# A change to a kernel

A Trainium2 kernel in raw Bass. Each change is traced through the code before it is run; then its result is given, and at the end why.

## The inputs

The reference program's inputs, by name, type and shape:

~~~text
x: float32 [8, 128, 512]
itok_B_0_7: int32 [8]
condB_scale: float32 [8]
itok_Bx4096x4096_0_255: int32 [8, 512, 512]
condB_wscale: float32 [8]
itok_Bx4096_0_255: int32 [8, 512]
condB_bscale: float32 [8]
_lenS: int32 [8]
L0_cond_W: float32 [512, 512]
L0_cond_Wr: float32 [8, 512]
L0_cond_A: float32 [8, 16, 512]
L0_cond_B: float32 [8, 512, 16]
L1_cond_weight: float32 [512, 512]
L1_cond_bias: float32 [512]
~~~

## The kernel

This version passes the check below.

~~~python
import concourse.bass as bass
from concourse import mybir
from contextlib import ExitStack
P = 128
BATCH = 8
SEQ = 128
D = 512
E = 8
R = 16
NW = 8
TOP_K = 2
LANG_BIAS = 5.0
SCALING = 2.0
KC = D // P
TOK = BATCH * SEQ
HALVES = 2
TH = TOK // HALVES
TILES = TOK // P
TPH = TILES // HALVES
ER = E * R
AG = ER + E
PAIRS = KC // 2
PD = 2 * D
QUADS = NW // 2
WQ_PIECES = PAIRS * QUADS
WQ_SLOTS = 6
WARM = 11
def cond_resid_kernel(nc, xw_t, x1_t, agbe_t, w1_t, wq_t, small_f, small_i, out_t):
    fp32 = mybir.dt.float32
    f32r = mybir.dt.float32r
    bf16 = mybir.dt.bfloat16
    i32 = mybir.dt.int32
    u32 = mybir.dt.uint32
    ALU = mybir.AluOpType
    ACT = mybir.ActivationFunctionType
    AX = mybir.AxisListType
    ctx = ExitStack()
    with ctx:
        def sb(name, shape, dt=fp32):
            return ctx.enter_context(nc.sbuf_tensor(name, shape, dt))
        def sem(name):
            return ctx.enter_context(nc.semaphore(name))
        xw = sb("xw", [P, KC, 2, D])
        x1 = sb("x1", [P, KC, TH])
        agbe = sb("agbe", [P, KC * AG + D])
        ag = agbe[:, 0:KC * AG].rearrange("p (k c) -> p k c", k=KC)
        be = agbe[:, KC * AG:KC * AG + D]
        act_hi = sb("act_hi", [P, 3, KC, TH], f32r)
        act_lo = sb("act_lo", [P, 3, KC, TH], f32r)
        Y_SLOT = [2, 0]
        w0_hi = sb("w0_hi", [P, KC, D], f32r)
        w0_lo = sb("w0_lo", [P, KC, D], f32r)
        ag_hl = sb("ag_hl", [P, KC, 2, AG], f32r)
        be_hi = sb("be_hi", [P, D], f32r)
        be_lo = sb("be_lo", [P, D], f32r)
        w1 = sb("w1", [P, PAIRS, PD])
        w1_hi = sb("w1_hi", [P, PAIRS, PD], f32r)
        w1_lo = sb("w1_lo", [P, PAIRS, PD], f32r)
        wq = sb("wq", [P, WQ_SLOTS, 2, PD], i32)
        hx = sb("hx", [P, TILES, 2, AG])
        hg = sb("hg", [P, TILES, ER])
        hgT_hi = sb("hgT_hi", [P, HALVES, TH], f32r)
        hgT_lo = sb("hgT_lo", [P, HALVES, TH], f32r)
        sf = sb("sf", [P, 3 * NW + KC])
        scale, wscale, bscale = (sf[:, i * NW:(i + 1) * NW] for i in range(3))
        bias_o = sf[:, 3 * NW:3 * NW + KC]
        si = sb("si", [P, 2 * NW + KC * NW], i32)
        expert = si[:, 0:NW]
        sif = sb("sif", [P, 2 * NW + KC * NW])
        wcoef = sb("wcoef", [P, NW])
        bcoef = sb("bcoef", [P, NW])
        slen = sb("slen", [P, NW])
        shift = slen[:, 0:1]
        bprod = sb("bprod", [P, KC, NW])
        bsum = sb("bsum", [P, KC])
        b1 = sb("b1", [P, KC])
        lane = sb("lane", [P, TOP_K, E])
        lbias = sb("lbias", [P, TILES, E])
        lg0 = sb("lg0", [P, TILES, E])
        lg = sb("lg", [P, TILES, E])
        top = sb("top", [P, TILES, 8])
        topi = sb("topi", [P, TILES, 8], u32)
        gap = sb("gap", [P, TILES])
        wts = sb("wts", [P, TILES, TOP_K])
        hot = sb("hot", [P, TILES, TOP_K, E])
        gates = sb("gates", [P, TILES, E])
        ident = sb("ident", [P, P])
        ones = nc.const_aps.tensor(1.0, [P, TH], bf16)
        tab = sb("tab", [P, 1])
        bank = [ctx.enter_context(nc.psum_tensor(f"bank{i}", [P, TH], fp32)) for i in range(8)]
        L0_BANK = [[0, 1, 2, 3], [4, 5, 6, 0]]
        H_BANK = [4 + n % 4 for n in range(TILES)]
        T_BANK = 7
        L1_BANK = [[1, 2, 3, 7], [4, 5, 6]]
        LAST_BANK = [0, 1]
        LAST_PIECE = HALVES * KC - 1
        OUT_PIECES = [(n // KC, n % KC, slice(0, TH)) for n in range(LAST_PIECE)]
        OUT_PIECES += [(HALVES - 1, KC - 1, slice(c, c + TH // 2)) for c in (0, TH // 2)]
        w0k0_in = sem("w0k0_in")
        x0k0_in = sem("x0k0_in")
        xw_in = [sem(f"xw_in{k}") for k in range(KC)]
        agbe_in = sem("agbe_in")
        x1_in = [sem(f"x1_in{j}") for j in range(2)]
        w1_in = sem("w1_in")
        wq_in = [sem(f"wq_in{j}") for j in range(WQ_PIECES)]
        sf_in = sem("sf_in")
        si_in = sem("si_in")
        out_stored = sem("out_stored")
        x_hi = sem("x_hi")
        sif_s = sem("sif_s")
        w0_hi_s = sem("w0_hi_s")
        ag_hi_s = sem("ag_hi_s")
        be_hi_s = sem("be_hi_s")
        w1_shifted = sem("w1_shifted")
        w1_hi_s = sem("w1_hi_s")
        hx_out = sem("hx_out")
        wts_s = sem("wts_s")
        hgT_hi_s = sem("hgT_hi_s")
        y_hi = sem("y_hi")
        out_s = sem("out_s")
        w0_first_hi = sem("w0_first_hi")
        w0_diag = sem("w0_diag")
        w0_lo_s = sem("w0_lo_s")
        x_lo = sem("x_lo")
        ag_lo_s = sem("ag_lo_s")
        be_lo_s = sem("be_lo_s")
        lg_s = sem("lg_s")
        gap_s = sem("gap_s")
        hg_s = sem("hg_s")
        hgT_lo_s = sem("hgT_lo_s")
        y_lo = sem("y_lo")
        dw = [sem(f"dw{k}") for k in range(KC)]
        w1_lo1_s = sem("w1_lo1_s")
        dve_step = sem("dve_step")
        lane_s = sem("lane_s")
        ident0 = sem("ident0")
        ident_s = sem("ident_s")
        wcoef_s = sem("wcoef_s")
        shift_s = sem("shift_s")
        b1_s = sem("b1_s")
        hsum_s = sem("hsum_s")
        ident1_s = sem("ident1_s")
        pool_step = sem("pool_step")
        w1_lo0_s = sem("w1_lo0_s")
        tile_mm = sem("tile_mm")
        l0_mm = sem("l0_mm")
        hgT_mm = sem("hgT_mm")
        l1_mm = sem("l1_mm")
        def x_of(h, k):
            return xw[:, k, 1, :] if h == 0 else x1[:, k, :]
        block = ctx.enter_context(nc.Block())
        @block.sync
        def _(sp):
            def load_wq(j):
                if j >= WQ_SLOTS:
                    for k in range(2):
                        sp.wait_ge(dw[k], 2 * (j - WQ_SLOTS + 1))
                q, d = j // QUADS, 2 * (j % QUADS)
                sp.dma_start(wq[:, j % WQ_SLOTS, :, :], wq_t[:, q, d:d + 2, :]).then_inc(wq_in[j], 16)
            sp.dma_start(xw[:, 0, 1, :], xw_t[:, 0, 1, :]).then_inc(x0k0_in, 16)
            for k in range(1, KC):
                sp.dma_start(xw[:, k, :, :], xw_t[:, k, :, :]).then_inc(xw_in[k], 16)
            sp.dma_start(agbe[:, :], agbe_t).then_inc(agbe_in, 16)
            sp.dma_start(sf[:, :], small_f).then_inc(sf_in, 16)
            sp.dma_start(si[:, :], small_i).then_inc(si_in, 16)
            for j in range(2):
                sp.dma_start(x1[:, 2 * j:2 * j + 2, :], x1_t[:, 2 * j:2 * j + 2, :]).then_inc(x1_in[j], 16)
            sp.dma_start(w1[:, :, :], w1_t).then_inc(w1_in, 16)
            for j in range(WQ_PIECES):
                load_wq(j)
            for n, (h, o, c) in enumerate(OUT_PIECES):
                sp.wait_ge(out_s, n + 1)
                sp.dma_start(out_t[:, h, o, c], xw[:, o, h, c]).then_inc(out_stored, 16)
            sp.wait_ge(out_stored, 16 * len(OUT_PIECES))
        @block.gpsimd
        def _(pool):
            steps = [0]
            def link(ins):
                steps[0] += 1
                ins.then_inc(pool_step, 1)
                pool.wait_ge(pool_step, steps[0])
            def constants():
                pool.wait_ge(sf_in, 16)
                nc.gpsimd.tensor_tensor(wcoef[:, :], scale, wscale, ALU.mult).then_inc(wcoef_s, 1)
                nc.gpsimd.tensor_tensor(bcoef[:, :], scale, bscale, ALU.mult)
                pool.wait_ge(sif_s, 1)
                link(nc.gpsimd.tensor_tensor(slen[:, :], scale, sif[:, NW:2 * NW], ALU.mult))
                n = NW // 2
                while n:
                    ins = nc.gpsimd.tensor_tensor(slen[:, 0:n], slen[:, 0:n], slen[:, n:2 * n], ALU.add)
                    link(ins) if n > 1 else ins.then_inc(shift_s, 1)
                    n //= 2
                link(nc.gpsimd.tensor_tensor(bprod[:, :, :], bcoef[:, :].unsqueeze(1).to_broadcast([P, KC, NW]),
                                             sif[:, 2 * NW:].rearrange("p (k i) -> p k i", k=KC), ALU.mult))
                n = NW // 2
                while n:
                    link(nc.gpsimd.tensor_tensor(bprod[:, :, 0:n], bprod[:, :, 0:n], bprod[:, :, n:2 * n], ALU.add))
                    n //= 2
                link(nc.gpsimd.tensor_tensor(bsum[:, :], bprod[:, :, 0:1].rearrange("p k i -> p (k i)"), bias_o, ALU.add))
                nc.gpsimd.tensor_tensor(b1[:, :], bsum[:, :], shift.to_broadcast([P, KC]), ALU.add).then_inc(b1_s, 1)
            nc.gpsimd.memset(ident[:, :], 0.0).then_inc(ident0, 1)
            nc.gpsimd.iota(lane[:, :, :], pattern=[[0, TOP_K], [1, E]], base=0, channel_multiplier=0,
                           allow_small_or_imprecise_dtypes=True).then_inc(lane_s, 1)
            pool.wait_ge(ident0, 1)
            nc.gpsimd.affine_select(out=ident[:, :], in_=ident[:, :], compare_op=ALU.not_equal, fill=1.0,
                                    base=0, pattern=[[-1, P]], channel_multiplier=1).then_inc(ident_s, 1)
            pool.wait_ge(lane_s, 1)
            constants()
            pool.wait_ge(lg_s, 1)
            for n in range(0, TILES, 2):
                nc.gpsimd.tensor_tensor(hg[:, n:n + 2, :], hx[:, n:n + 2, 0, 0:ER], hx[:, n:n + 2, 1, 0:ER],
                                        ALU.add).then_inc(hsum_s, 1)
            for k in range(2):
                c = slice(k * D, (k + 1) * D)
                pool.wait_ge(w1_hi_s, k + 1)
                nc.gpsimd.tensor_tensor(w1_lo[:, 0, c], w1[:, 0, c], w1_hi[:, 0, c].bitcast(fp32),
                                        ALU.subtract).then_inc(w1_lo0_s, 1)
            pool.wait_ge(dw[2], 3)
            pool.wait_ge(dw[3], 1)
            for k in range(2, KC):
                c = (k % 2) * D + k * P
                nc.gpsimd.tensor_tensor(w1[:, 1, c:c + P], w1[:, 1, c:c + P], ident[:, :],
                                        ALU.add).then_inc(ident1_s, 1)
        @block.scalar
        def _(act):
            act.dma_start(xw[:, 0, 0, :], xw_t[:, 0, 0, :]).then_inc(w0k0_in, 16)
            nc.scalar.activation(tab[:, :], ones[:, 0:1], ACT.Sigmoid)
            def split_x(h, k):
                nc.scalar.copy(act_hi[:, h, k, :], x_of(h, k)).then_inc(x_hi, 1)
            def evacuate(n):
                act.wait_ge(tile_mm, n + 1)
                nc.scalar.copy(hx[:, n, :, :],
                               bank[H_BANK[n]][:, 0:2 * AG].rearrange("p (t c) -> p t c", t=2)).then_inc(hx_out, 1)
            def split_hgT(h):
                act.wait_ge(hgT_mm, h + 1)
                nc.scalar.copy(hgT_hi[:, h, :], bank[T_BANK][:, :]).then_inc(hgT_hi_s, 1)
            def split_y(n):
                h, m = n // KC, n % KC
                act.wait_ge(l0_mm, n + 1)
                nc.scalar.copy(act_hi[:, Y_SLOT[h], m, :], bank[L0_BANK[h][m]][:, :]).then_inc(y_hi, 1)
            def split_w1(k):
                act.wait_ge(dw[k], NW)
                nc.scalar.copy(w1_hi[:, k // 2, (k % 2) * D:(k % 2 + 1) * D],
                               w1[:, k // 2, (k % 2) * D:(k % 2 + 1) * D]).then_inc(w1_hi_s, 1)
            act.wait_ge(x0k0_in, 16)
            split_x(0, 0)
            for k in range(1, KC):
                act.wait_ge(xw_in[k], 16)
                split_x(0, k)
                act.wait_ge(w0_diag, k + 1)
                nc.scalar.copy(w0_hi[:, k, :], xw[:, k, 0, :]).then_inc(w0_hi_s, 1)
            act.wait_ge(agbe_in, 16)
            nc.scalar.copy(ag_hl[:, :, 0, :], ag).then_inc(ag_hi_s, 1)
            act.wait_ge(si_in, 16)
            nc.scalar.copy(sif[:, :], si[:, :]).then_inc(sif_s, 1)
            for k in range(KC):
                act.wait_ge(x1_in[k // 2], 16)
                split_x(1, k)
            nc.scalar.copy(be_hi[:, :], be).then_inc(be_hi_s, 1)
            act.wait_ge(w1_in, 16)
            act.wait_ge(shift_s, 1)
            for q in range(PAIRS):
                nc.scalar.activation(w1[:, q, :], w1[:, q, :], ACT.Identity,
                                     bias=shift).then_inc(w1_shifted, 1)
            for n in range(TILES):
                evacuate(n)
            act.wait_ge(gap_s, 1)
            for j, sign in ((0, -1.0), (1, 1.0)):
                nc.scalar.activation(wts[:, :, j], gap[:, :], ACT.Sigmoid, scale=sign).then_inc(wts_s, 1)
            split_hgT(0)
            split_y(0)
            split_w1(0)
            split_y(1)
            split_w1(1)
            split_y(2)
            split_y(3)
            split_hgT(1)
            for n in range(KC, 2 * KC):
                split_y(n)
            split_w1(2)
            split_w1(3)
            act.wait_ge(b1_s, 1)
            for n, (h, o, c) in enumerate(OUT_PIECES):
                act.wait_ge(l1_mm, n + 1)
                b = L1_BANK[h][o] if n < LAST_PIECE else LAST_BANK[n - LAST_PIECE]
                nc.scalar.activation(xw[:, o, h, c], bank[b][:, 0:c.stop - c.start], ACT.Identity,
                                     bias=b1[:, o:o + 1]).then_inc(out_s, 1)
        @block.vector
        def _(dve):
            steps = [0]
            def link(ins):
                steps[0] += 1
                ins.then_inc(dve_step, 1)
                dve.wait_ge(dve_step, steps[0])
            def x_low(h, k):
                dve.wait_ge(x_hi, KC * h + k + 1)
                nc.vector.tensor_tensor(act_lo[:, h, k, :], x_of(h, k), act_hi[:, h, k, :].bitcast(fp32),
                                        ALU.subtract).then_inc(x_lo, 1)
            def w0_low(k):
                nc.vector.tensor_tensor(w0_lo[:, k, :], xw[:, k, 0, :], w0_hi[:, k, :].bitcast(fp32),
                                        ALU.subtract).then_inc(w0_lo_s, 1)
            def w0_identity(k):
                dg = xw[:, k, 0, k * P:(k + 1) * P]
                nc.vector.tensor_tensor(dg, dg, ident[:, :], ALU.add).then_inc(w0_diag, 1)
            def w0_rows(k):
                dve.wait_ge(xw_in[k], 16)
                w0_identity(k)
                x_low(0, k)
                dve.wait_ge(w0_hi_s, k + 1)
                w0_low(k)
            def language_bias():
                dve.wait_ge(si_in, 16)
                dve.wait_ge(lane_s, 1)
                link(nc.vector.tensor_tensor(lbias[:, :, :], lane[:, 0, :].unsqueeze(1).to_broadcast([P, TILES, E]),
                                             expert.unsqueeze(2).to_broadcast([P, TILES, E]), ALU.is_equal))
                link(nc.vector.tensor_scalar(lbias[:, :, :], lbias[:, :, :], LANG_BIAS, None, ALU.mult))
            def add_identity0():
                dve.wait_ge(w1_shifted, 1)
                for j in range(2):
                    c = j * D + j * P
                    last = nc.vector.tensor_tensor(w1[:, 0, c:c + P], w1[:, 0, c:c + P], ident[:, :], ALU.add)
                link(last)
            def add_delta(k, i):
                q, j = k // 2, (k // 2) * QUADS + i // 2
                c = slice((k % 2) * D, (k % 2 + 1) * D)
                dve.wait_ge(wq_in[j], 16)
                if i:
                    dve.wait_ge(dw[k], i)
                nc.vector.scalar_tensor_tensor(w1[:, q, c], wq[:, j % WQ_SLOTS, i % 2, c], wcoef[:, i:i + 1],
                                               w1[:, q, c], ALU.mult, ALU.add).then_inc(dw[k], 1)
            def add_pair(q, i):
                add_delta(2 * q, i)
                add_delta(2 * q + 1, i)
            def route():
                dve.wait_ge(hx_out, TILES)
                link(nc.vector.tensor_tensor(lg0[:, :, :], hx[:, :, 0, ER:AG], hx[:, :, 1, ER:AG], ALU.add))
                nc.vector.tensor_tensor(lg[:, :, :], lg0[:, :, :], lbias[:, :, :], ALU.add).then_inc(lg_s, 1)
                dve.wait_ge(lg_s, 1)
                for n in range(TILES):
                    last = nc.vector.max(top[:, n, :], lg[:, n, :])
                link(last)
                nc.vector.tensor_tensor(gap[:, :], top[:, :, 1], top[:, :, 0], ALU.subtract).then_inc(gap_s, 1)
                for n in range(TILES):
                    last = nc.vector.max_index(topi[:, n, :], top[:, n, :], lg[:, n, :])
                link(last)
                link(nc.vector.tensor_tensor(
                    hot[:, :, :, :], lane[:, :, :].unsqueeze(1).to_broadcast([P, TILES, TOP_K, E]),
                    topi[:, :, 0:TOP_K].unsqueeze(3).to_broadcast([P, TILES, TOP_K, E]), ALU.is_equal))
                dve.wait_ge(wts_s, TOP_K)
                link(nc.vector.scalar_tensor_tensor(
                    hot[:, :, :, :].rearrange("p t j e -> p (t j) e"),
                    hot[:, :, :, :].rearrange("p t j e -> p (t j) e"), SCALING,
                    wts[:, :, :].rearrange("p t j -> p (t j)").unsqueeze(2).to_broadcast([P, TILES * TOP_K, E]),
                    ALU.mult, ALU.mult))
                link(nc.vector.tensor_tensor(gates[:, :, :], hot[:, :, 0, :], hot[:, :, 1, :], ALU.add))
                for h in range(HALVES):
                    dve.wait_ge(hsum_s, 2 * (h + 1))
                    gate(h)
            def gate(h):
                ts = slice(h * TPH, (h + 1) * TPH)
                h4 = hg[:, ts, :].rearrange("p t (e r) -> p t e r", e=E)
                nc.vector.tensor_tensor(h4, h4, gates[:, ts, :].unsqueeze(3).to_broadcast([P, TPH, E, R]),
                                        ALU.mult).then_inc(hg_s, 1)
            def hgT_low(h):
                dve.wait_ge(hgT_hi_s, h + 1)
                nc.vector.tensor_tensor(hgT_lo[:, h, :], bank[T_BANK][:, :], hgT_hi[:, h, :].bitcast(fp32),
                                        ALU.subtract).then_inc(hgT_lo_s, 1)
            def y_low(n):
                h, m = n // KC, n % KC
                dve.wait_ge(y_hi, n + 1)
                nc.vector.tensor_tensor(act_lo[:, Y_SLOT[h], m, :], bank[L0_BANK[h][m]][:, :],
                                        act_hi[:, Y_SLOT[h], m, :].bitcast(fp32), ALU.subtract).then_inc(y_lo, 1)
            def w1_low(k):
                q, c = k // 2, slice((k % 2) * D, (k % 2 + 1) * D)
                dve.wait_ge(w1_hi_s, k + 1)
                nc.vector.tensor_tensor(w1_lo[:, q, c], w1[:, q, c], w1_hi[:, q, c].bitcast(fp32),
                                        ALU.subtract).then_inc(w1_lo1_s, 1)
            dve.wait_ge(w0k0_in, 16)
            nc.vector.tensor_copy(w0_hi[:, 0, P:D], xw[:, 0, 0, P:D]).then_inc(w0_first_hi, 1)
            dve.wait_ge(ident_s, 1)
            w0_identity(0)
            dve.wait_ge(w0_diag, 1)
            nc.vector.tensor_copy(w0_hi[:, 0, 0:P], xw[:, 0, 0, 0:P]).then_inc(w0_hi_s, 1)
            dve.wait_ge(w0_first_hi, 1)
            dve.wait_ge(w0_hi_s, 1)
            w0_low(0)
            x_low(0, 0)
            w0_rows(1)
            w0_rows(2)
            w0_rows(3)
            dve.wait_ge(ag_hi_s, 1)
            nc.vector.tensor_tensor(ag_hl[:, :, 1, :], ag, ag_hl[:, :, 0, :].bitcast(fp32),
                                    ALU.subtract).then_inc(ag_lo_s, 1)
            for k in range(KC):
                x_low(1, k)
            dve.wait_ge(be_hi_s, 1)
            nc.vector.tensor_tensor(be_lo[:, :], be, be_hi[:, :].bitcast(fp32), ALU.subtract).then_inc(be_lo_s, 1)
            language_bias()
            add_identity0()
            dve.wait_ge(wcoef_s, 1)
            for i in range(3):
                add_pair(0, i)
            route()
            for i in range(3, 6):
                add_pair(0, i)
            hgT_low(0)
            for i in range(6, NW):
                add_pair(0, i)
            for n in range(KC):
                y_low(n)
            hgT_low(1)
            dve.wait_ge(w1_shifted, PAIRS)
            add_delta(2, 0)
            add_delta(2, 1)
            add_delta(3, 0)
            add_delta(2, 2)
            for n in range(KC, 2 * KC):
                y_low(n)
            dve.wait_ge(ident1_s, 2)
            for i in range(1, NW - 2):
                add_delta(3, i)
                add_delta(2, i + 2)
            add_delta(3, NW - 2)
            w1_low(2)
            add_delta(3, NW - 1)
            w1_low(3)
        @block.tensor
        def _(pe):
            def mm3(dst, w_hi, w_lo, a_hi, a_lo, first, last):
                nc.tensor.matmul(dst, w_hi, a_hi, start=first, stop=False)
                nc.tensor.matmul(dst, w_hi, a_lo, start=False, stop=False)
                return nc.tensor.matmul(dst, w_lo, a_hi, start=False, stop=last)
            def l0_step(h, m, k):
                mm3(bank[L0_BANK[h][m]][:, :], w0_hi[:, k, m * P:(m + 1) * P], w0_lo[:, k, m * P:(m + 1) * P],
                    act_hi[:, h, k, :], act_lo[:, h, k, :], k == 0, False)
            def l0_rows(k):
                pe.wait_ge(w0_lo_s, k + 1)
                pe.wait_ge(x_lo, k + 1)
                for m in range(KC):
                    l0_step(0, m, k)
            def lora_step(h, m):
                mm3(bank[L0_BANK[h][m]][:, :], be_hi[:, m * P:(m + 1) * P], be_lo[:, m * P:(m + 1) * P],
                    hgT_hi[:, h, :], hgT_lo[:, h, :], False, True).then_inc(l0_mm, 1)
            def experts(n):
                if n >= 4:
                    pe.wait_ge(hx_out, n - 3)
                h, c = n // TPH, (n % TPH) * P
                for k in range(KC):
                    nc.tensor.matmul(bank[H_BANK[n]][:, 0:2 * AG], act_hi[:, h, k, c:c + P],
                                     ag_hl[:, k, :, :].rearrange("p t c -> p (t c)"), start=k == 0, stop=False)
                    last = nc.tensor.matmul(bank[H_BANK[n]][:, 0:AG], act_lo[:, h, k, c:c + P],
                                            ag_hl[:, k, 0, :], start=False, stop=k == KC - 1)
                last.then_inc(tile_mm, 1)
            def transpose_hg(h):
                pe.wait_ge(hg_s, h + 1)
                for j in range(TPH):
                    last = nc.tensor.transpose(bank[T_BANK][:, j * P:(j + 1) * P], hg[:, h * TPH + j, :], ident[:, :])
                last.then_inc(hgT_mm, 1)
            def l1_step(b, h, o, k, c=slice(0, TH)):
                s, w = Y_SLOT[h], (k % 2) * D + o * P
                return mm3(bank[b][:, 0:c.stop - c.start], w1_hi[:, k // 2, w:w + P], w1_lo[:, k // 2, w:w + P],
                           act_hi[:, s, k, c], act_lo[:, s, k, c], k == 0, k == KC - 1)
            for _ in range(WARM):
                nc.tensor.matmul(bank[T_BANK][:, :], ones[:, 0:P], ones, start=True, stop=True)
            pe.wait_ge(w0_first_hi, 1)
            pe.wait_ge(x_hi, 1)
            for m in list(range(1, KC)) + [0]:
                if m == 0:
                    pe.wait_ge(w0_hi_s, 1)
                nc.tensor.matmul(bank[L0_BANK[0][m]][:, :], w0_hi[:, 0, m * P:(m + 1) * P], act_hi[:, 0, 0, :],
                                 start=True, stop=False)
            pe.wait_ge(w0_lo_s, 1)
            for m in range(KC):
                nc.tensor.matmul(bank[L0_BANK[0][m]][:, :], w0_lo[:, 0, m * P:(m + 1) * P], act_hi[:, 0, 0, :],
                                 start=False, stop=False)
            pe.wait_ge(x_lo, 1)
            for m in range(KC):
                nc.tensor.matmul(bank[L0_BANK[0][m]][:, :], w0_hi[:, 0, m * P:(m + 1) * P], act_lo[:, 0, 0, :],
                                 start=False, stop=False)
            l0_rows(1)
            l0_rows(2)
            pe.wait_ge(ag_lo_s, 1)
            pe.wait_ge(x_lo, KC)
            for n in range(TPH):
                experts(n)
            pe.wait_ge(x_lo, 2 * KC)
            for n in range(TPH, TILES):
                experts(n)
            l0_rows(3)
            pe.wait_ge(hx_out, 5)
            for k in range(KC):
                l0_step(1, 0, k)
            pe.wait_ge(hx_out, 6)
            for k in range(KC):
                l0_step(1, 1, k)
            pe.wait_ge(hx_out, 7)
            for k in range(2):
                l0_step(1, 2, k)
            pe.wait_ge(hx_out, TILES)
            pe.wait_ge(ident_s, 1)
            transpose_hg(0)
            for k in range(2, KC):
                l0_step(1, 2, k)
            pe.wait_ge(be_lo_s, 1)
            pe.wait_ge(hgT_lo_s, 1)
            for m in range(KC):
                lora_step(0, m)
            transpose_hg(1)
            pe.wait_ge(y_lo, 1)
            for k in range(KC):
                l0_step(1, KC - 1, k)
            pe.wait_ge(hgT_lo_s, 2)
            for m in range(KC):
                lora_step(1, m)
            pe.wait_ge(y_lo, KC)
            for k in range(2):
                pe.wait_ge(w1_lo0_s, k + 1)
                for o in range(KC):
                    l1_step(L1_BANK[0][o], 0, o, k)
            for o in range(KC - 1):
                pe.wait_ge(y_lo, KC + max(o + 1, 2))
                for k in range(2):
                    l1_step(L1_BANK[1][o], 1, o, k)
            pe.wait_ge(y_lo, 2 * KC)
            for k in range(2):
                l1_step(LAST_BANK[0], 1, KC - 1, k, OUT_PIECES[LAST_PIECE][2])
            pe.wait_ge(w1_lo1_s, 1)
            for o in range(KC):
                l1_step(L1_BANK[0][o], 0, o, 2)
            pe.wait_ge(w1_lo1_s, 2)
            for o in range(KC):
                l1_step(L1_BANK[0][o], 0, o, 3).then_inc(l1_mm, 1)
            for o in range(KC - 1):
                l1_step(L1_BANK[1][o], 1, o, 2)
                l1_step(L1_BANK[1][o], 1, o, 3).then_inc(l1_mm, 1)
            pe.wait_ge(out_s, 1)
            for n in range(2):
                for k in range(2 if n == 0 else 0, KC):
                    last = l1_step(LAST_BANK[n], 1, KC - 1, k, OUT_PIECES[LAST_PIECE + n][2])
                last.then_inc(l1_mm, 1)
def kernel(x, itok_B_0_7, condB_scale, itok_Bx4096x4096_0_255, condB_wscale, itok_Bx4096_0_255, condB_bscale,
           _lenS, L0_cond_W, L0_cond_Wr, L0_cond_A, L0_cond_B, L1_cond_weight, L1_cond_bias):
    import numpy as np
    import concourse.bacc as bacc
    from concourse import mybir as mb
    from concourse.bass_utils import run_bass_kernel_spmd
    def rows_on_partitions(m):
        return np.asarray(m).reshape(KC, P, -1).transpose(1, 0, 2)
    def every_partition(v):
        return np.broadcast_to(np.asarray(v), (P, NW))
    x = np.asarray(x).reshape(HALVES, TH, KC, P).transpose(3, 0, 2, 1)
    ag = np.concatenate([np.asarray(L0_cond_A).reshape(ER, D), np.asarray(L0_cond_Wr)], axis=0)
    be = np.asarray(L0_cond_B).transpose(0, 2, 1).reshape(ER, D)
    wq = np.asarray(itok_Bx4096x4096_0_255)
    arrays = {
        "xw_t": np.stack([rows_on_partitions(np.asarray(L0_cond_W).T), x[:, 0]], axis=2),
        "x1_t": x[:, 1],
        "agbe_t": np.concatenate([rows_on_partitions(ag.T).reshape(P, KC * AG), be], axis=1),
        "w1_t": rows_on_partitions(np.asarray(L1_cond_weight).T).reshape(P, PAIRS, PD),
        "wq_t": wq.transpose(2, 0, 1).reshape(PAIRS, 2, P, NW, D).transpose(2, 0, 3, 1, 4).reshape(P, PAIRS, NW, PD),
        "small_f": np.concatenate([every_partition(condB_scale), every_partition(condB_wscale),
                                   every_partition(condB_bscale), np.asarray(L1_cond_bias).reshape(KC, P).T], axis=1),
        "small_i": np.concatenate([every_partition(itok_B_0_7), every_partition(_lenS),
                                   np.asarray(itok_Bx4096_0_255).reshape(NW, KC, P).transpose(2, 1, 0).reshape(P, -1)],
                                  axis=1),
    }
    nc = bacc.Bacc("TRN2", target_bir_lowering=False, num_devices=1)
    args = []
    for name in arrays:
        arrays[name] = np.ascontiguousarray(arrays[name])
        a = arrays[name]
        args.append(nc.dram_tensor(name, a.shape, mb.dt.from_np(a.dtype), kind="ExternalInput").ap())
    out = nc.dram_tensor("out_t", (P, HALVES, KC, TH), mb.dt.float32, kind="ExternalOutput").ap()
    cond_resid_kernel(nc, *args, out)
    r = run_bass_kernel_spmd(nc, [arrays], core_ids=[0])
    out_t = r.results[0]["out_t"]
    return out_t.transpose(1, 3, 2, 0).reshape(BATCH, SEQ, D)
~~~

## The check

Each version is built for the chip and then run in the instruction-level simulator with its race detector on. The run must end, and the outputs must be finite and agree with the reference within bounds. A version can fail by a data race, a semaphore race, a deadlock, NaN or inf, wrong values, a read of memory that it has not written, or a refusal by the build. The simulator fills memory that was never written with NaN and refuses most reads of bytes that still belong to an earlier tile. The race detector takes semaphore waits and drains, with what follows from them, as order. Queue order serves between TensorE's matmuls and transposes, except in the row-tile case below; on another engine it does not order a compute instruction's write after an earlier compute instruction's read, whatever the distance. It also counts as data races, when nothing orders them, two engines on one PSUM bank and 32-partition quadrant, reads included; two matmuls from different row tiles of one tiling mode into one bank and quadrant; and two Pool instructions in which different Q7 cores both read or both write the same 16 partitions, the cores being counted from each operand's start partition. A wait on an engine's compute instruction covers its earlier compute instructions. Most reads of SBUF or PSUM bytes last written under another tensor's name are refused, padding included.

## Change 1, to the kernel above

~~~diff
--- before.py
+++ after.py
@@ -24,7 +24,8 @@
 QUADS = NW // 2
 WQ_PIECES = PAIRS * QUADS
 WQ_SLOTS = 6
-WARM = 11
+WARM = 9
+FIRST = D - P
 def cond_resid_kernel(nc, xw_t, x1_t, agbe_t, w1_t, wq_t, small_f, small_i, out_t):
     fp32 = mybir.dt.float32
     f32r = mybir.dt.float32r
@@ -41,6 +42,8 @@
         def sem(name):
             return ctx.enter_context(nc.semaphore(name))
         xw = sb("xw", [P, KC, 2, D])
+        xwf = xw[:, 0, :, :].rearrange("p t c -> p (t c)")
+        xwf_t = xw_t[:, 0, :, :].rearrange("p t c -> p (t c)")
         x1 = sb("x1", [P, KC, TH])
         agbe = sb("agbe", [P, KC * AG + D])
         ag = agbe[:, 0:KC * AG].rearrange("p (k c) -> p k c", k=KC)
@@ -119,7 +122,7 @@
         y_hi = sem("y_hi")
         out_s = sem("out_s")
         w0_first_hi = sem("w0_first_hi")
-        w0_diag = sem("w0_diag")
+        w0_first_lo = sem("w0_first_lo")
         w0_lo_s = sem("w0_lo_s")
         x_lo = sem("x_lo")
         ag_lo_s = sem("ag_lo_s")
@@ -135,6 +138,7 @@
         lane_s = sem("lane_s")
         ident0 = sem("ident0")
         ident_s = sem("ident_s")
+        w0_diag = sem("w0_diag")
         wcoef_s = sem("wcoef_s")
         shift_s = sem("shift_s")
         b1_s = sem("b1_s")
@@ -157,7 +161,8 @@
                         sp.wait_ge(dw[k], 2 * (j - WQ_SLOTS + 1))
                 q, d = j // QUADS, 2 * (j % QUADS)
                 sp.dma_start(wq[:, j % WQ_SLOTS, :, :], wq_t[:, q, d:d + 2, :]).then_inc(wq_in[j], 16)
-            sp.dma_start(xw[:, 0, 1, :], xw_t[:, 0, 1, :]).then_inc(x0k0_in, 16)
+            sp.dma_start(xwf[:, FIRST:2 * D], xwf_t[:, FIRST:2 * D]).then_inc(x0k0_in, 16)
+            sp.dma_start(xwf[:, 0:FIRST], xwf_t[:, 0:FIRST]).then_inc(w0k0_in, 16)
             for k in range(1, KC):
                 sp.dma_start(xw[:, k, :, :], xw_t[:, k, :, :]).then_inc(xw_in[k], 16)
             sp.dma_start(agbe[:, :], agbe_t).then_inc(agbe_in, 16)
@@ -204,6 +209,11 @@
             pool.wait_ge(ident0, 1)
             nc.gpsimd.affine_select(out=ident[:, :], in_=ident[:, :], compare_op=ALU.not_equal, fill=1.0,
                                     base=0, pattern=[[-1, P]], channel_multiplier=1).then_inc(ident_s, 1)
+            pool.wait_ge(ident_s, 1)
+            for k in range(1, KC):
+                pool.wait_ge(xw_in[k], 16)
+                dg = xw[:, k, 0, k * P:(k + 1) * P]
+                nc.gpsimd.tensor_tensor(dg, dg, ident[:, :], ALU.add).then_inc(w0_diag, 1)
             pool.wait_ge(lane_s, 1)
             constants()
             pool.wait_ge(lg_s, 1)
@@ -223,7 +233,6 @@
                                         ALU.add).then_inc(ident1_s, 1)
         @block.scalar
         def _(act):
-            act.dma_start(xw[:, 0, 0, :], xw_t[:, 0, 0, :]).then_inc(w0k0_in, 16)
             nc.scalar.activation(tab[:, :], ones[:, 0:1], ACT.Sigmoid)
             def split_x(h, k):
                 nc.scalar.copy(act_hi[:, h, k, :], x_of(h, k)).then_inc(x_hi, 1)
@@ -247,7 +256,7 @@
             for k in range(1, KC):
                 act.wait_ge(xw_in[k], 16)
                 split_x(0, k)
-                act.wait_ge(w0_diag, k + 1)
+                act.wait_ge(w0_diag, k)
                 nc.scalar.copy(w0_hi[:, k, :], xw[:, k, 0, :]).then_inc(w0_hi_s, 1)
             act.wait_ge(agbe_in, 16)
             nc.scalar.copy(ag_hl[:, :, 0, :], ag).then_inc(ag_hi_s, 1)
@@ -299,14 +308,9 @@
             def w0_low(k):
                 nc.vector.tensor_tensor(w0_lo[:, k, :], xw[:, k, 0, :], w0_hi[:, k, :].bitcast(fp32),
                                         ALU.subtract).then_inc(w0_lo_s, 1)
-            def w0_identity(k):
-                dg = xw[:, k, 0, k * P:(k + 1) * P]
-                nc.vector.tensor_tensor(dg, dg, ident[:, :], ALU.add).then_inc(w0_diag, 1)
             def w0_rows(k):
-                dve.wait_ge(xw_in[k], 16)
-                w0_identity(k)
                 x_low(0, k)
-                dve.wait_ge(w0_hi_s, k + 1)
+                dve.wait_ge(w0_hi_s, k)
                 w0_low(k)
             def language_bias():
                 dve.wait_ge(si_in, 16)
@@ -375,16 +379,20 @@
                 dve.wait_ge(w1_hi_s, k + 1)
                 nc.vector.tensor_tensor(w1_lo[:, q, c], w1[:, q, c], w1_hi[:, q, c].bitcast(fp32),
                                         ALU.subtract).then_inc(w1_lo1_s, 1)
+            dve.wait_ge(x0k0_in, 16)
+            nc.vector.tensor_copy(w0_hi[:, 0, FIRST:D], xw[:, 0, 0, FIRST:D]).then_inc(w0_first_hi, 1)
+            dve.wait_ge(w0_first_hi, 1)
+            nc.vector.tensor_tensor(w0_lo[:, 0, FIRST:D], xw[:, 0, 0, FIRST:D], w0_hi[:, 0, FIRST:D].bitcast(fp32),
+                                    ALU.subtract).then_inc(w0_first_lo, 1)
+            x_low(0, 0)
             dve.wait_ge(w0k0_in, 16)
-            nc.vector.tensor_copy(w0_hi[:, 0, P:D], xw[:, 0, 0, P:D]).then_inc(w0_first_hi, 1)
+            nc.vector.tensor_copy(w0_hi[:, 0, P:FIRST], xw[:, 0, 0, P:FIRST]).then_inc(w0_first_hi, 1)
             dve.wait_ge(ident_s, 1)
-            w0_identity(0)
-            dve.wait_ge(w0_diag, 1)
-            nc.vector.tensor_copy(w0_hi[:, 0, 0:P], xw[:, 0, 0, 0:P]).then_inc(w0_hi_s, 1)
-            dve.wait_ge(w0_first_hi, 1)
-            dve.wait_ge(w0_hi_s, 1)
-            w0_low(0)
-            x_low(0, 0)
+            link(nc.vector.tensor_tensor(xw[:, 0, 0, 0:P], xw[:, 0, 0, 0:P], ident[:, :], ALU.add))
+            nc.vector.tensor_copy(w0_hi[:, 0, 0:P], xw[:, 0, 0, 0:P]).then_inc(w0_first_hi, 1)
+            dve.wait_ge(w0_first_hi, 3)
+            nc.vector.tensor_tensor(w0_lo[:, 0, 0:FIRST], xw[:, 0, 0, 0:FIRST], w0_hi[:, 0, 0:FIRST].bitcast(fp32),
+                                    ALU.subtract).then_inc(w0_lo_s, 1)
             w0_rows(1)
             w0_rows(2)
             w0_rows(3)
@@ -462,22 +470,39 @@
                            act_hi[:, s, k, c], act_lo[:, s, k, c], k == 0, k == KC - 1)
             for _ in range(WARM):
                 nc.tensor.matmul(bank[T_BANK][:, :], ones[:, 0:P], ones, start=True, stop=True)
+            def first(w, m, a, start=False):
+                nc.tensor.matmul(bank[L0_BANK[0][m]][:, :], w[:, 0, m * P:(m + 1) * P], a[:, 0, 0, :],
+                                 start=start, stop=False)
             pe.wait_ge(w0_first_hi, 1)
             pe.wait_ge(x_hi, 1)
-            for m in list(range(1, KC)) + [0]:
-                if m == 0:
-                    pe.wait_ge(w0_hi_s, 1)
-                nc.tensor.matmul(bank[L0_BANK[0][m]][:, :], w0_hi[:, 0, m * P:(m + 1) * P], act_hi[:, 0, 0, :],
-                                 start=True, stop=False)
+            first(w0_hi, KC - 1, act_hi, True)
+            pe.wait_ge(w0_first_lo, 1)
+            first(w0_lo, KC - 1, act_hi)
+            pe.wait_ge(x_lo, 1)
+            first(w0_hi, KC - 1, act_lo)
+            pe.wait_ge(w0_first_hi, 2)
+            for m in (1, 2):
+                first(w0_hi, m, act_hi, True)
+                first(w0_hi, m, act_lo)
+            pe.wait_ge(w0_first_hi, 3)
+            first(w0_hi, 0, act_hi, True)
+            first(w0_hi, 0, act_lo)
             pe.wait_ge(w0_lo_s, 1)
+            for m in range(KC - 1):
+                first(w0_lo, m, act_hi)
+            pe.wait_ge(w0_hi_s, 1)
+            pe.wait_ge(x_hi, 2)
             for m in range(KC):
-                nc.tensor.matmul(bank[L0_BANK[0][m]][:, :], w0_lo[:, 0, m * P:(m + 1) * P], act_hi[:, 0, 0, :],
+                nc.tensor.matmul(bank[L0_BANK[0][m]][:, :], w0_hi[:, 1, m * P:(m + 1) * P], act_hi[:, 0, 1, :],
                                  start=False, stop=False)
-            pe.wait_ge(x_lo, 1)
+            pe.wait_ge(x_lo, 2)
             for m in range(KC):
-                nc.tensor.matmul(bank[L0_BANK[0][m]][:, :], w0_hi[:, 0, m * P:(m + 1) * P], act_lo[:, 0, 0, :],
+                nc.tensor.matmul(bank[L0_BANK[0][m]][:, :], w0_hi[:, 1, m * P:(m + 1) * P], act_lo[:, 0, 1, :],
                                  start=False, stop=False)
-            l0_rows(1)
+            pe.wait_ge(w0_lo_s, 2)
+            for m in range(KC):
+                nc.tensor.matmul(bank[L0_BANK[0][m]][:, :], w0_lo[:, 1, m * P:(m + 1) * P], act_hi[:, 0, 1, :],
+                                 start=False, stop=False)
             l0_rows(2)
             pe.wait_ge(ag_lo_s, 1)
             pe.wait_ge(x_lo, KC)
~~~

### Trace

1. Hunks in order:
- Constants: WARM goes 11 to 9, and FIRST = 512 - 128 = 384.
- Views `xwf` and `xwf_t` flatten `xw[:, 0, :, :]` and its DRAM twin to 1024 columns.
- Semaphores: `w0_first_lo` is new, and the declaration of `w0_diag` moves.
- Sync: k = 0 loads as flat columns 384:1024 (`x0k0_in`) and 0:384 (`w0k0_in`).
- Pool: diagonal adds for k = 1..3, incrementing `w0_diag`.
- Scalar: its DMA is removed, and its wait becomes `w0_diag, k`.
- Vector helpers: `w0_identity` and the `xw_in` wait are removed, and `w0_hi_s` is waited at k.
- Vector head: k = 0 is split in pieces 384:512, 128:384 and 0:128, with `w0_first_hi` reaching 3.
- - Tensor: k = 0 and k = 1 are reordered over banks 0-3, k = 0 through a helper `first`.

2. Is the flattened view legal, and does it cover the bytes? `xw` is `[P, KC, 2, D]`, so at k = 0 index t steps 512 elements and c steps 1, which merges to one run of 1024. Columns 384:512 are the last W0 block and 512:1024 are x. Columns 0:384 are W0 blocks 0..2. The two DMAs are disjoint and together fill k = 0. The DRAM side has the same shape. Partitions stay in dim 0, and nothing runs past the row.

3. Who reads k = 0 bytes, and behind which wait? Scalar's `split_x(0, 0)` reads x behind `x0k0_in, 16`. Vector's first copy reads `xw[:, 0, 0, 384:512]` behind the same semaphore. The copy of `P:FIRST` and the add on 0:128 come after `dve.wait_ge(w0k0_in, 16)`. Each semaphore has a single DMA, so 16 means the whole transfer has landed.

4. Vector head, run by hand.
- The copy of 384:512 makes `w0_first_hi` 1, and it is waited at 1 before the subtract that reads that piece. The subtract makes `w0_first_lo` 1.
- `x_low(0, 0)` waits `x_hi` 1 and makes `x_lo` 1.
- The copy of 128:384 makes `w0_first_hi` 2.
- The add on 0:128 goes through `link`, with `dve_step` waited at 1, so the next copy does not read stale bytes.
- That copy makes `w0_first_hi` 3, and `dve.wait_ge(w0_first_hi, 3)` precedes the subtract over 0:384, which makes `w0_lo_s` 1.

`w0_lo` is written in 384:512 and 0:384 without overlap. Every increment of `w0_first_hi` comes from this one engine, whose queue is strict FIFO, so value 2 can only mean the first two copies. Later `link` calls go on from steps 1, matching the semaphore.

5. Does Pool order its new adds? `ident` is written by memset, then by affine_select behind `ident0`. The new `pool.wait_ge(ident_s, 1)` follows before the first read of `ident`. The Trainium skill's GPSIMD Engine Reference warns that consecutive Pool instructions are no barrier between the cores; the wait supplies the order here. Each add is on 128 partitions from partition 0, so core c touches only 16c to 16c+15. For k = 1, 2, 3 the columns are 128:256, 256:384 and 384:512 of different rows k, each behind `xw_in[k], 16`. All operands are fp32 in SBUF, which Pool can reach. The iota on `lane` still gets its `lane_s` wait later.

6. Do the diagonal adds collide with other readers of `xw[:, k, 0, :]`? Scalar's `split_x(0, k)` reads `[:, k, 1, :]`, which is disjoint. Its W0 copy waits `w0_diag, k`: for k = 1 value 1 and for k = 3 value 3, which are Pool's first and third adds. Vector's old `xw_in[k]` wait is gone; can `x_low(0, k)` read x early? It waits `x_hi, k + 1`, raised by the scalar copy issued after `act.wait_ge(xw_in[k], 16)`, so the landing is implied. `w0_low(k)` waits `w0_hi_s, k`.

7. Recount `w0_hi_s`. Vector no longer increments it, so only Scalar does: k = 1 gives 1, k = 2 gives 2, k = 3 gives 3. The waits are `k` on Vector and 1 on Tensor before `w0_hi[:, 1]`. These match. `w0_lo_s` remains 1 for k = 0 and k + 1 for the others, so `l0_rows(2)` at 3 and `l0_rows(3)` at 4 are right.

8. Tensor, k = 0.
- Bank 3: hi×hi with start behind `w0_first_hi` 1 and `x_hi` 1, lo×hi behind `w0_first_lo`, and hi×lo behind `x_lo` 1.
- Banks 1 and 2: behind `w0_first_hi` 2, hi×hi with start, then hi×lo.
- Bank 0: behind 3, the same pair.
- Then lo×hi for m = 0, 1, 2 behind `w0_lo_s` 1.

Each bank has exactly one start, issued first in that bank, and all three products once. Could one start clear another group's bits? The zero region is one 2 KiB bank, and the four groups sit in four banks.

9. Tensor, k = 1. hi×hi runs behind `w0_hi_s` 1 and `x_hi` 2, hi×lo behind `x_lo` 2, and lo×hi behind `w0_lo_s` 2. That is twelve matmuls with start=False, replacing `l0_rows(1)` with the same terms. Nothing is dropped or doubled.

10. Can the waits form a cycle? Pool now waits `xw_in[1..3]` before `constants()`; those are sync loads with no wait in front. Scalar waits for Pool's `w0_diag`, and reaches `sif_s` only after that. Pool needs `sif_s` only in `constants()`, after the adds. Vector needs `ident_s` and Scalar's copies. Scalar never waits for Vector there. No cycle appears.

11. The late writes of `xw` by Scalar's output step need every earlier read finished. Pool's adds reach Scalar through `w0_diag` 3. Vector's W0 reads reach Tensor through `w0_lo_s` 4 and `w0_first_lo`, then return through `l1_mm`. Scalar's own early reads go through `x_hi` and `w0_hi_s` to Vector, then Tensor, then `l1_mm`. The two k = 0 DMAs are covered through Vector's waits.

12. WARM 9 still only fills bank 7, which `experts(3)` restarts on the same engine. One more semaphore stays below the 256 on the core, of which some are reserved, and no SBUF tensor is added. Rounding changes only by accumulation order in layer 0; routing reads the expert banks, whose sums are untouched.

13. The riskiest new access is Pool's in-place add on `xw[:, k, 0, ...]` against Scalar's copy and Vector's subtract. `act.wait_ge(w0_diag, k)` closes the first and `dve.wait_ge(w0_hi_s, k)` the second. No fault was found in the counts, banks or order, so the forecast is a pass.

Verdict before the run: it passes the check (chance of passing: 94 in 100).

### Result

The version passed the check.

## Why change 1 passed

A near version failed with a semaphore race:

~~~text
SemaphoreRace: Activation (I-153) increments semaphore 123:w0_hi_s from 1 to 2 and is not ordered after DVE (I-261)'s wait for it >= 1, which can be met by DVE (I-258) (incremented it to 1) and also by this update: on hardware the wait may pass after either.
~~~

From that version to this one:

~~~diff
--- before.py
+++ after.py
@@ -311,5 +311,5 @@
             def w0_rows(k):
                 x_low(0, k)
-                dve.wait_ge(w0_hi_s, k + 1)
+                dve.wait_ge(w0_hi_s, k)
                 w0_low(k)
             def language_bias():
@@ -390,7 +390,6 @@
             dve.wait_ge(ident_s, 1)
             link(nc.vector.tensor_tensor(xw[:, 0, 0, 0:P], xw[:, 0, 0, 0:P], ident[:, :], ALU.add))
-            nc.vector.tensor_copy(w0_hi[:, 0, 0:P], xw[:, 0, 0, 0:P]).then_inc(w0_hi_s, 1)
-            dve.wait_ge(w0_first_hi, 2)
-            dve.wait_ge(w0_hi_s, 1)
+            nc.vector.tensor_copy(w0_hi[:, 0, 0:P], xw[:, 0, 0, 0:P]).then_inc(w0_first_hi, 1)
+            dve.wait_ge(w0_first_hi, 3)
             nc.vector.tensor_tensor(w0_lo[:, 0, 0:FIRST], xw[:, 0, 0, 0:FIRST], w0_hi[:, 0, 0:FIRST].bitcast(fp32),
                                     ALU.subtract).then_inc(w0_lo_s, 1)
@@ -486,5 +485,5 @@
                 first(w0_hi, m, act_hi, True)
                 first(w0_hi, m, act_lo)
-            pe.wait_ge(w0_hi_s, 1)
+            pe.wait_ge(w0_first_hi, 3)
             first(w0_hi, 0, act_hi, True)
             first(w0_hi, 0, act_lo)
@@ -492,5 +491,5 @@
             for m in range(KC - 1):
                 first(w0_lo, m, act_hi)
-            pe.wait_ge(w0_hi_s, 2)
+            pe.wait_ge(w0_hi_s, 1)
             pe.wait_ge(x_hi, 2)
             for m in range(KC):
~~~

The easiest place to break was `w0_hi_s`. In the kernel before the change, Vector and Activation both incremented it. They were ordered because Vector also produced `w0_diag`: `w0_identity(1)` came after `dve.wait_ge(w0_hi_s, 1)`, and Activation waited for it before its copy.

The change moves those adds to Pool, so `act.wait_ge(w0_diag, k)` orders nothing after Vector's k = 0 copies. The near version still let Vector's copy of `w0_hi[:, 0, 0:P]` increment `w0_hi_s`. The message says that DVE (I-261)'s wait for at least 1 can be met by DVE (I-258) or by Activation (I-153). I-261 is likely `dve.wait_ge(w0_hi_s, 1)` before the `w0_lo` subtract. Had Activation's increment met it, the subtract could have read block 0 before its copy finished.

This version gives the block-0 copy `.then_inc(w0_first_hi, 1)`. Vector alone increments that semaphore, and the readers wait for 3. Activation alone increments `w0_hi_s`, to 1, 2 and 3, so the waits become `dve.wait_ge(w0_hi_s, k)` and, in Tensor, `pe.wait_ge(w0_hi_s, 1)`. The deciding rule, that an increment which a wait did not count and which could also meet it must be ordered after that wait or after the increments it counted, fits the message.

The trace in hindsight. The forecast was right. Step 7 decided it, with step 4: "Vector no longer increments it, so only Scalar does", and `w0_first_hi` rises on one engine to 3. Recounted, `w0_hi_s` ends at 3 and `w0_lo_s` at 4, and the waits match. Step 7 treated this as a recount and did not say that moving `w0_diag` to Pool removed the old order between the two incrementing engines. Step 13 named Pool's in-place add as the riskiest access; its closing waits hold, but the near version failed at the shared semaphore. The run settles the checker's view of the cycle question in step 10 and the late `xw` writes in step 11; behaviour on a chip is not run.

To carry over. When work moves to another engine, list each semaphore that two engines increment and check whether the moved instruction's own semaphore was what ordered those increments. If it was, give each engine its own semaphore, or order each uncounted increment again after the wait or after the increments that the wait counts, and recount every wait.
